# A change to a kernel

A Trainium2 kernel in Tile for eight cores. Each change is traced through the code before it is run; then its result is given, and at the end why.

## The inputs

From the reference program:

~~~python
kernel_name = 'mk_seq_postln_d1_jaxref_r4_233e1b'
_drawn_inputs = setup_float32
def setup_float32(seed: int=0):
    np.random.seed(seed)
    _w = jnp.asarray
    def _L0_attn_setup():
        import jax, jax.numpy as jnp
        import numpy as np
        D_MODEL = 512
        HEADS = 16
        HEAD_DIM = D_MODEL // HEADS
        key = jax.random.key(0)
        k1, k2, k3 = jax.random.split(key, 3)
        B, S = (1, 512)
        x = jax.random.normal(k1, (B, S, D_MODEL), dtype=jnp.float32)
        Wqkv_w = jax.random.normal(k2, (D_MODEL + 2 * HEAD_DIM, D_MODEL), dtype=jnp.float32) * D_MODEL ** (-0.5)
        Wqkv_b = jnp.zeros((D_MODEL + 2 * HEAD_DIM,), dtype=jnp.float32)
        out_w = jax.random.normal(k3, (D_MODEL, D_MODEL), dtype=jnp.float32) * D_MODEL ** (-0.5)
        out_b = jnp.zeros((D_MODEL,), dtype=jnp.float32)
        return {'x': x, 'Wqkv_w': Wqkv_w, 'Wqkv_b': Wqkv_b, 'out_w': out_w, 'out_b': out_b}
    _L0_attn_in = _L0_attn_setup()
    def _L0_ffn_setup():
        import jax, jax.numpy as jnp
        import numpy as np
        B, S, D, E, FF, TOPK = (4, 512, 512, 8, 128, 2)
        key = jax.random.key(0)
        k0, k1, k2, k3, k4 = jax.random.split(key, 5)
        x = jax.random.normal(k0, (B, S, D), dtype=jnp.float32)
        router_w = jax.random.normal(k1, (E, D), dtype=jnp.float32) * 0.02
        w1 = jax.random.normal(k2, (E, D, FF), dtype=jnp.float32) * 0.02
        w2 = jax.random.normal(k3, (E, FF, D), dtype=jnp.float32) * 0.02
        w3 = jax.random.normal(k4, (E, D, FF), dtype=jnp.float32) * 0.02
        return {'x': x, 'router_w': router_w, 'w1': w1, 'w2': w2, 'w3': w3}
    _L0_ffn_in = _L0_ffn_setup()
    _d = {'L0_attn_x': _L0_attn_in['x'], 'L0_attn_Wqkv_w': _L0_attn_in['Wqkv_w'], 'L0_attn_Wqkv_b': _L0_attn_in['Wqkv_b'], 'L0_attn_out_w': _L0_attn_in['out_w'], 'L0_attn_out_b': _L0_attn_in['out_b'], 'L0_ffn_router_w': _L0_ffn_in['router_w'], 'L0_ffn_w1': _L0_ffn_in['w1'], 'L0_ffn_w2': _L0_ffn_in['w2'], 'L0_ffn_w3': _L0_ffn_in['w3']}
    _x0 = _d['L0_attn_x']
    _d['L0_attn_x'] = jax.random.normal(jax.random.fold_in(jax.random.key(0), 1), (2, 2048, 512), dtype=_x0.dtype)
    del _x0
    return _d
def setup_float32(seed=0):
    import zlib
    import numpy as np
    out = dict(_drawn_inputs(seed))
    spreads = {'L0_attn_Wqkv_b': (0.0, 0.1), 'L0_attn_out_b': (0.0, 0.1)}
    factors = {'L0_ffn_router_w': 3.723, 'L0_ffn_w1': 3.29, 'L0_ffn_w2': 3.215, 'L0_ffn_w3': 3.214}
    for name, (base, spread) in spreads.items():
        noise = np.random.default_rng([zlib.crc32(name.encode()), seed]).standard_normal(out[name].shape)
        drawn = base * np.exp(spread * noise) if base else spread * noise
        out[name] = jnp.asarray(drawn.astype(out[name].dtype))
    for name, factor in factors.items():
        out[name] = (out[name] * factor).astype(out[name].dtype)
    return out
def setup_inputs():
    return {k: jnp.asarray(v).astype(jnp.bfloat16) for k, v in setup_float32(0).items()}
~~~

## The kernel

This version passes the check below. Parts that the changes do not touch are left out, as marked.

~~~python
from collections import deque
import numpy as np
import ml_dtypes
import concourse.bass as bass
import concourse.tile as tile
from concourse import mybir
from concourse.libnrt import PhysicalAddress, get_dma_mask_from_physical, logical_to_physical_core_id
F32 = mybir.dt.float32
F16 = mybir.dt.float16
BF = mybir.dt.bfloat16
ACTF = mybir.ActivationFunctionType
OP = mybir.AluOpType
SHIFT = 50.0
# ... lines 14 to 17 left out
WARM = 1.3
ET = mybir.EngineType
# ... lines 20 to 38 left out
def kernel(tc, ins, outs):
# ... lines 40 to 51 left out
    iota_dram = nc.inline_tensor(np.tile(np.arange(8, dtype=np.float32), (128, 1)), name="iota8")
    with (
# ... lines 54 to 68 stand in the diff
        goods = const([128, 8, 64], BF, "goods")
        unsafe = const([1, 1], mybir.dt.int32, "unsafe")
        recv = [const([128, 8, 512], BF, f"recv{s}") for s in range(4)]
        with tc.collective(
            replica_groups=[list(range(8))],
            shared_outs=[kvall[:], goods[:], slow_dram[:, :, :]] + [r[:] for r in recv],
            sems=7,
        ) as cc:
            pid_sp = nc.sync.partition_id()
            pid_v = nc.vector.partition_id()
            c_sp = nc.sync.snap(pid_sp % 4)
# ... lines 80 to 86 stand in the diff
            bq = const([128, 4], BF, "bq")
            mask = const([128, 32], BF, "mask")
            obb = const([128, 512], BF, "obb")
            own = const([128, 4, 512], BF, "own")
            rwn = const([8, 512], BF, "rwn")
            iota8 = const([128, 8], F32, "iota8")
# ... lines 93 to 98 stand in the diff
            nc.scalar.dma_start(bkv[:], bqkv[512:576].unsqueeze(0).broadcast_to([128, 64]))
            wq_v = wqkv[0:512, :].rearrange("(g p) d -> p g d", p=128)
            with tc.manual_schedule(engines={ET.SP}):
                for j in (0, 2):
                    nc.sync.dma_start(xt[:, j:j + 2, :], xv[bass.ds(c_sp, 1), :, j:j + 2, :].rearrange("o p j d -> (o p) j d"))
                nc.sync.dma_start(wqn[:, 0:2], wq_v[:, 0:2])
                with nc.allow_non_contiguous_dma(reason="small bias"):
                    nc.sync.dma_start(bq[:], bqkv[0:512].rearrange("(g p) -> p g", p=128))
                nc.sync.dma_start(wqn[:, 2:4], wq_v[:, 2:4])
                nc.sync.dma_start(mask[:], mask_dram[bass.ds(c_sp, 1)].rearrange("o p q -> (o p) q"))
            warm = const([128, 256], BF, "warm")
# ... lines 110 to 117 left out
            Vx = const([128, 4, 4, 33], F16, "Vx")
            nc.gpsimd.memset(Vx[:], 1.0)
# ... lines 120 to 129 stand in the diff
                n = 512 if dt == F32 else 1024
                free.rotate(-1)
# ... lines 132 to 152 left out
            def mtile(dt=F32):
                return psM.tile([128, 512 if dt == F32 else 1024], dt, name="M", tag="M")[:]
            accb = psA.tile([128, 512], F32, name="accb")
            cols = [0.0]
            def mm(o, lhsT, rhs, **kw):
                cols[0] += int(np.prod(o.shape[1:])) * lhsT.shape[0] / 128
                nc.tensor.matmul(o, lhsT=lhsT, rhs=rhs, **kw)
            def tp(o, i, ident):
                cols[0] += int(np.prod(o.shape[1:]))
                nc.tensor.transpose(o, i, ident)
            def keep_warm(n, o=None):
                for _ in range(n):
                    mm(accb[:, 264:512] if o is None else o[:, 0:248], lhsT=warm[:, 0:128], rhs=warm[:, 0:248], start=o is not None, stop=True, skip_group_check=True)
            man = tc.manual_schedule(engines={ET.PE, ET.Activation, ET.DVE})
            man.__enter__()
            nc.vector.memset(warm[:], 0.25)
            own_slot = [None] + [nc.vector.snap((pid_v // 4) * 4 + (pid_v + dl) % 4) for dl in range(1, 4)]
            early = const([128, 1], BF, "early")
# ... lines 171 to 179 stand in the diff
            nc.vector.tensor_copy(wkvT[:].rearrange("p k e -> p (k e)"), ps[:, 0:256])
            keep_warm(4)
            def halves(dst, src, g):
                if g % 2 == 0:
                    nc.scalar.copy(dst, src)
                else:
                    nc.vector.tensor_copy(dst, src)
# ... lines 187 to 199 left out
            for j in range(4):
                for k in range(4):
                    mm(pskv[:, j * 64:(j + 1) * 64], lhsT=xT[:, k, j * 128:(j + 1) * 128], rhs=wkvT[:, k, :],
                       start=(k == 0), stop=(k == 3), skip_group_check=True)
            nc.vector.tensor_tensor(
                kvn[:].rearrange("p (j e) -> p j e", j=4), pskv[:, 0:256].rearrange("p (j e) -> p j e", j=4),
                bkv[:].unsqueeze(1).broadcast_to([128, 4, 64]), op=OP.add)
            with tc.high_priority():
                cc.remote_dma_broadcast_einops(kvall[:], kvn[:], remote_sem=cc.sems[0], repeat="R p f -> S p R f")
            cc.wait_inc(cc.sems[0], 16, acquire=[kvall[:]])
            KT = const([128, 4, 512], F16, "KT")
            KM = const([128, 16, 128], F16, "KM")
            QT = const([128, 4, 512], F16, "QT")
# ... lines 213 to 219 stand in the diff
                nc.gpsimd.tensor_copy(Vx[:, dl, :, 0:32], kvr[:, :, 32:64])
            def build_k(dl, pst):
                for j in range(4):
                    mm(pst[:, j * 128:(j + 1) * 128], lhsT=kr[:, dl, j].rearrange("p r e -> p (r e)"),
                       rhs=ident16[:], start=True, stop=True, skip_group_check=True)
                inst = nc.vector.tensor_copy(KT[:, dl, :], pst)
                km[dl] = nc.gpsimd.tensor_copy(KM[:, :, 32 * dl:32 * dl + 32], KT[:, dl, :].rearrange("p (b i) -> p b i", i=32))
                return inst
# ... lines 228 to 231 left out
            def q_proj(s, g0, g1, ps):
                for g in range(g0, g1):
                    for k in range(4):
                        mm(ps[:, g * 128:(g + 1) * 128], lhsT=wqT[:, k, g * 128:(g + 1) * 128], rhs=xT[:, k, 128 * s:128 * s + 128],
                           start=(k == 0), stop=(k == 3), skip_group_check=True)
                nc.vector.tensor_tensor(
                    QT[:, g0:g1, 128 * s:128 * s + 128], ps[:, g0 * 128:g1 * 128].rearrange("p (g t) -> p g t", t=128),
                    bqf[:, g0:g1].unsqueeze(2).broadcast_to([128, g1 - g0, 128]), op=OP.add)
# ... lines 240 to 244 left out
            def remote_kv():
# ... lines 246 to 248 left out
            xb = const([128, 4, 512], F32, "xb")
            xb16 = const([128, 512], F16, "xb16")
            def early_loads():
                with tc.manual_schedule(engines={ET.SP}):
# ... lines 253 to 255 left out
                    nc.sync.dma_start(obb[:], ob[0:512].unsqueeze(0).broadcast_to([128, 512]))
                    nc.sync.dma_start(iota8[:], iota_dram[:, :])
                    nc.sync.dma_start(w1s[:], w1[:, :, :].rearrange("e (p k) f -> p e k f", k=4))
            def late_loads():
# ... lines 260 to 265 stand in the diff
                    for m in range(4):
                        mm(ps[32 * dl:32 * dl + 32, 128 * m:128 * m + 128], lhsT=ident16[:, 32 * m:32 * m + 32], rhs=Vx[:, dl, :, 0:32],
                           start=True, stop=True, skip_group_check=True)
                nc.vector.tensor_copy(VM[:, :, 0:32].rearrange("p (j m) e -> p m j e", m=4), ps.rearrange("p (m j e) -> p m j e", m=4, j=4))
            owT = const([128, 4, 512], BF, "owT")
            rwT = const([128, 4, 8], BF, "rwT")
            def prep_ow(g):
                def f():
                    ps = ctile(BF)
                    for k in range(4):
                        tp(ps[:, k * 128:(k + 1) * 128], own[:, k, g * 128:(g + 1) * 128], identb[:])
                    with tc.high_priority():
                        nc.vector.tensor_copy(owT[:, g, :], ps[:, 0:512])
                return f
            def prep_rw():
                ps = ctile(BF)
                for k in range(4):
# ... lines 283 to 309 stand in the diff
                nc.vector.tensor_scalar(rs[:], mv[:, 1:2], 1e-5, None, op0=OP.add)
                rs2 = wp.tile([128, 1], F32, name="rs2")
                nc.gpsimd.tensor_tensor(rs2[:], rs[:], mhalf[:], op=OP.pow)
                return rs2
            def normalize(dst, src, stats, then=None):
                mv = wp.tile([128, 2], F32, name="mv")
                nc.vector.bn_aggr(mv[:], stats[:])
                rs2 = rstd(mv)
                def scale():
                    nc.vector.tensor_scalar(dst, src, mv[:, 0:1], rs2[:], op0=OP.subtract, op1=OP.mult)
# ... lines 320 to 378 left out
            def down_mm(st, es, ps, hf, start):
                for e in es:
                    mm(ps, lhsT=st["h"][:, e, :], rhs=w2s[:, e, hf * 256:hf * 256 + 256], start=(start and e == es[0]), stop=True, skip_group_check=True)
            def half(hf):
                return slice(hf * 256, hf * 256 + 256)
            def post_steps(s, send=None):
                st = {}
                def s_ctx():
                    ps = ctile(F16)
                    ctx_t(st, s, 0, ps)
                    ctx_t(st, s, 1, ps)
# ... lines 390 to 408 stand in the diff
                        tp(ps[:, k * 128:(k + 1) * 128], st["x1"][:, bass.ds(k, 128, 4)], ident16[:])
                    st["x1T"] = wp.tile([128, 4, 128], F16, name="x1T")
                    with tc.high_priority():
                        nc.vector.tensor_copy(st["x1T"][:].rearrange("p k q -> p (k q)"), ps[:, 0:512])
                def s_router():
                    ps = ctile()
                    router_mm(st, ps)
                    with tc.high_priority():
# ... lines 417 to 424 stand in the diff
                            nc.vector.tensor_copy(x[:], ps)
                            st["u", eh] = silu_u(x[:])
# ... lines 427 to 434 stand in the diff
                            nc.vector.tensor_tensor(st["v", eh][:], st["u", eh][:], ps, op=OP.mult)
                        return evac
                    return f
                def s_gate():
                    ps = mtile(F16)
                    gate_tp(st, range(8), ps)
                    def evac():
                        for eh in range(2):
                            nc.vector.tensor_tensor(h_out(st, range(4 * eh, 4 * eh + 4)), st["v", eh][:], ps[:, eh * 512:(eh + 1) * 512], op=OP.mult)
                    return evac
                def s_down0():
                    st["ps"] = mtile()
                    for e in range(4):
                        mm(st["ps"], lhsT=st["h"][:, e, :], rhs=w2s[:, e, :], start=(e == 0), stop=True, skip_group_check=True)
                    second.append(s_down1)
# ... lines 450 to 456 stand in the diff
                        ("gate", "M", [("router", 3), ("up3b", 1)], s_gate), ("down", "M", [("gate", 1)], s_down0)]
            def flag_send():
                ge = wp.tile([128, 64], F32, name="ge")
                r = rec[:].rearrange("p s h -> p (s h)")
                nc.gpsimd.tensor_scalar(ge[:], r, REC_LO, None, op0=OP.is_ge)
                le = wp.tile([128, 64], F32, name="le")
                nc.gpsimd.tensor_scalar(le[:], r, REC_HI, None, op0=OP.is_le)
                nc.gpsimd.tensor_tensor(good[:], ge[:], le[:], op=OP.mult)
# ... lines 465 to 484 left out
            def normalize_halves(dst, o):
# ... lines 486 to 492 left out
                nc.vector.scalar_tensor_tensor(nmr[:], mv[:, 0:1], -1.0, rs[:], op0=OP.mult, op1=OP.mult)
                nc.scalar.activation(dst[:, half(1)], o[1], ACTF.Identity, bias=nmr[:], scale=rs[:])
                nc.vector.tensor_scalar(dst[:, half(0)], o[0], mv[:, 0:1], rs[:], op0=OP.subtract, op1=OP.mult)
            def tail():
                st = tst
                pt = sbank(F16)[:, 0]
                ctx_t(st, 3, 1, pt)
                nc.vector.tensor_copy(st["ctxT"][:, 2:4].rearrange("p g q -> p (g q)"), pt[:, 256:512])
                keep_warm(3)
                for hf in range(2):
# ... lines 503 to 509 stand in the diff
                    for k in (2 * p, 2 * p + 1):
                        tp(pt[:, (k % 2) * 128:(k % 2) * 128 + 128], st["x1"][:, bass.ds(k, 128, 4)], ident16[:])
# ... lines 512 to 515 left out
                pu = [mtile(), accb[:]]
# ... lines 517 to 541 left out
            def send(s):
                for arm in tc.SwitchCoreId([mybir.EngineType.Pool, mybir.EngineType.SP], n=NODE_CORES):
                    me = arm.logical % 8
                    dst = PhysicalAddress.from_phys(logical_to_physical_core_id(arm.logical - me), node_id=arm.node_id_4)
                    total = 0
                    for r in range(1, 8):
                        total += bin(get_dma_mask_from_physical(logical_to_physical_core_id(arm.logical - me + r), dst.phys)).count("1")
                    if me:
                        cc.remote_dma(recv[s][:, me, :], osb[:, s, :], remote_sem=cc.sems[1 + s], pid=dst.pnc, routing_id=dst.rid,
                                      dma_engine_mask=get_dma_mask_from_physical(arm.pa.phys, dst.phys))
                    else:
                        cc.wait_entry_barrier(synchronizes=[])
                        cc.wait_inc(cc.sems[1 + s], total, acquire=[recv[s][:]])
# ... lines 555 to 658 stand in the diff
                                        src[:, :, 0:32], rc.unsqueeze(2).broadcast_to([128, 8, 32]), op=OP.mult)
                if slow:
                    return
                if hh == 1 and s != 3:
                    add_bg(s, post_steps(s, send))
# ... lines 664 to 732 stand in the diff
            assert not steps
            man.__exit__(None, None, None)
            def slow_path():
                smask = pp.tile([128, 512], BF, name="smask", tag="P")
                nc.sync.dma_start(smask[:], smask_dram[bass.ds(c_sp, 1)].rearrange("o p q -> (o p) q"))
                onesk = warm[:, 0:128]
                nc.vector.memset(onesk, 1.0)
                negm = xt[:]
                nc.gpsimd.tensor_tensor(xb[:, 3, :], xt[:, 3, :], obb[:], op=OP.add)
                for s in range(4):
# ... lines 743 to 745 left out
                    for h in range(16):
# ... lines 747 to 755 left out
                        for p in range(2 if s else 0):
                            f = sbank()
                            for i in range(2):
                                mm(f[:, i, 0:128 * s], lhsT=q, rhs=KT[32 * r:32 * r + 32, 2 * p + i, 0:128 * s],
                                   start=True, stop=True, skip_group_check=True)
                            nc.vector.tensor_reduce(mx[:, h, p + 1:p + 2], f[:, :, 0:128 * s], axis=mybir.AxisListType.XY, op=OP.max)
                    m1 = wp.tile([128, 16], F32, name="m1")
                    nc.vector.tensor_reduce(m1[:], mx[:], axis=mybir.AxisListType.X, op=OP.max)
                    mw = pp.tile([128, 16, 32], BF, name="mw", tag="P")
                    nc.vector.tensor_scalar(mw[:], m1[:].unsqueeze(2).broadcast_to([128, 16, 32]), -1.0, None, op0=OP.mult)
                    ps = mtile(BF)
                    for g in range(4):
# ... lines 768 to 780 stand in the diff
                            evac()
                        if second:
                            second.pop()()()
                        run_all()
                inc = cc.remote_dma_broadcast_einops(slow_dram[:, :, :], osb[:].rearrange("p s d -> p (s d)"), remote_sem=cc.sems[6], repeat="R p f -> S R p f")
# ... lines 786 to 793 left out
~~~

## The check

Each version is built for the chip and then run in the instruction-level simulator with its race detector on. The run must end, and the outputs must be finite and agree with the reference within bounds. A version can fail by a data race, a semaphore race, a deadlock, NaN or inf, wrong values, a read of memory that it has not written, or a refusal by the build. The simulator fills memory that was never written with NaN and refuses most reads of bytes that still belong to an earlier tile. Tile gives a tile its slot at its first write; tiles of one tag take their slots in the order in which the code first writes them, while other ready work may be reordered; a deadlock over slots is found when the kernel is built.

## Change 1, to the kernel above

~~~diff
--- before.py
+++ after.py
@@ -54,15 +54,15 @@
         tc.tile_pool(name="const", bufs=1) as cp,
         tc.tile_pool(name="work", bufs=2) as wp,
         tc.tile_pool(name="moe", bufs=3) as mp,
-        tc.tile_pool(name="probs", bufs=8) as pp,
+        tc.tile_pool(name="probs", bufs=12) as pp,
         tc.tile_pool(name="psS0", bufs=1, space=PSUM) as psS0,
         tc.tile_pool(name="psS1", bufs=1, space=PSUM) as psS1,
         tc.tile_pool(name="psS2", bufs=1, space=PSUM) as psS2,
         tc.tile_pool(name="psA", bufs=1, space=PSUM) as psA,
         tc.tile_pool(name="psM", bufs=1, space=PSUM) as psM,
     ):
-        def const(shape, dt, name):
-            return cp.tile(shape, dt, name=name)
+        def const(shape, dt, name, **kw):
+            return cp.tile(shape, dt, name=name, **kw)
         kvn = const([128, 256], F16, "kvn")
         kvall = const([128, 8, 256], F16, "kvall")
         good = const([128, 64], BF, "good")
@@ -80,7 +80,7 @@
             xt = const([128, 4, 512], BF, "xt")
             xv = x[0].rearrange("(j p c) d -> c p j d", p=128, c=4)
             wkvn = const([64, 512], BF, "wkvn")
-            wqn = const([128, 4, 512], BF, "wqn")
+            wqn = const([128, 4, 512], BF, "wqn", tag="wqn_osb")
             identb = const([128, 128], BF, "identb")
             ident16 = const([128, 128], F16, "ident16")
             bkv = const([128, 64], BF, "bkv")
@@ -93,6 +93,7 @@
             w1s = const([128, 8, 4, 128], BF, "w1s")
             w3s = const([128, 8, 4, 128], BF, "w3s")
             w2s = const([128, 8, 512], BF, "w2s")
+            xT, wqT = w2s[:, 0:4], w2s[:, 4:8]
             nc.scalar.dma_start(identb[:], idb_dram[:, :])
             nc.scalar.dma_start(wkvn[:], wqkv[512:576, :])
             nc.scalar.dma_start(ident16[:], id16_dram[:, :])
@@ -120,10 +121,11 @@
             VM = const([128, 16, 33], F16, "VM")
             nc.gpsimd.memset(VM[:], 1.0)
             Pd = {}
-            for m in range(1, 4):
-                for a in range(6):
-                    t = const([128, 2, 2, 128], BF, f"Pd{m}_{a}")
-                    nc.gpsimd.memset(t[:, :, :, 0:32 * m], 0.0)
+            for m in range(4):
+                for a in range(4):
+                    t = const([128, 2, 4, 128], BF, f"Pd{m}_{a}")
+                    if m:
+                        nc.gpsimd.memset(t[:, :, :, 0:32 * m], 0.0)
                     Pd[m, a] = t
             free = deque([(psS0, "S0"), (psS1, "S1"), (psS2, "S2")])
             def sbank(dt=F32):
@@ -171,9 +173,7 @@
             nc.vector.tensor_copy(early[:], warm[:, bass.ds(own_slot[1], 1)])
             mm(accb[:], lhsT=warm[:, 0:128], rhs=warm[:].unsqueeze(1).broadcast_to([128, 2, 256]), start=True, stop=True, skip_group_check=True)
             keep_warm(NWARM)
-            xT = const([128, 4, 512], BF, "xT")
             wkvT = const([128, 4, 64], BF, "wkvT")
-            wqT = const([128, 4, 512], BF, "wqT")
             ps = mtile(BF)
             for k in range(4):
                 tp(ps[:, k * 64:(k + 1) * 64], wkvn[:, k * 128:(k + 1) * 128], identb[0:64, 0:64])
@@ -213,7 +213,7 @@
             bqf = const([128, 4], F32, "bqf")
             nc.vector.tensor_copy(bqf[:], bq[:])
             km = {}
-            kr = const([128, 4, 4, 4, 32], F16, "kr")
+            kr = const([128, 4, 4, 4, 32], F16, "kr", tag="kr_ctx")
             def repeat_k(dl, kv):
                 kvr = kv.rearrange("p (j e) -> p j e", j=4)
                 nc.vector.tensor_copy(kr[:, dl], kvr[:, :, 0:32].unsqueeze(2).broadcast_to([128, 4, 4, 32]))
@@ -260,6 +260,8 @@
                 with tc.manual_schedule(engines={ET.SP}):
                     d = nc.sync.dma_start(w3s[:], w3[:, :, :].rearrange("e (p k) f -> p e k f", k=4))
                     tc.add_manual_dep(d.ins, arrived[0].ins.name, mybir.DependencyInfo(mybir.DependencyClass.Sync, mybir.DependencyReason.DATA), reason="after the K/V exchange")
+            def w2_load():
+                with tc.manual_schedule(engines={ET.SP}):
                     nc.sync.dma_start(w2s[:], w2[:, :, :].rearrange("e p d -> p e d"))
             def build_vm(ps):
                 for dl in range(4):
@@ -283,27 +285,28 @@
                     tp(ps[:, k * 8:(k + 1) * 8], rwn[:, bass.ds(k, 128, 4)], identb[0:8, 0:8])
                 nc.vector.tensor_copy(rwT[:].rearrange("p k e -> p (k e)"), ps[:, 0:32])
             steps = []
+            log = []
             done = {}
             second = []
             now = [0]
             def add_bg(slot, new):
                 for name, kind, deps, fn in new:
                     steps.append(((slot, name), kind, [((slot, d), g) for d, g in deps], fn, now[0]))
-            def run_bg(kind):
-                for st in sorted(steps, key=lambda st: st[0][1] != "oproj"):
+            def run_bg(kind, tile_=None):
+                for st in sorted(steps, key=lambda st: (st[0][1] != "oproj", st[0][0])):
                     name, k, deps, fn, born = st
-                    if k in kind and now[0] > born and all(d in done and now[0] - done[d] >= g for d, g in deps):
+                    if k in kind and (tile_ is None or name[1] in ("up1a", "up1b", "up3a", "up3b", "oproj")) and now[0] > born and all(d in done and now[0] - done[d] >= g for d, g in deps):
                         steps.remove(st)
                         done[name] = now[0]
-                        return fn() or (lambda: None)
+                        log.append((now[0], *name))
+                        return (fn(tile_) if tile_ else fn()) or (lambda: None)
                 return None
             def ctile(dt=F32):
                 t = sbank(dt)[:, 0]
                 free.rotate(1)
                 return t
             rec = const([128, 4, 16], F32, "rec")
-            ctx = const([128, 4, 512], F16, "ctx")
-            osb = const([128, 4, 512], BF, "osb")
+            osb = const([128, 4, 512], BF, "osb", tag="wqn_osb")
             out_v = out.rearrange("b (s p c) d -> b s p c d", s=4, p=128, c=4)
             def rstd(mv):
                 rs = wp.tile([128, 1], F32, name="rs")
@@ -390,19 +393,19 @@
                     st["ctxT"] = wp.tile([128, 4, 128], F16, name="ctxT")
                     with tc.high_priority():
                         nc.vector.tensor_copy(st["ctxT"][:].rearrange("p g q -> p (g q)"), ps[:, 0:512])
-                def residual(ps, name, res, dst, then=None):
-                    y = wp.tile([128, 512], F32, name=name)
+                def residual(ps, res, dst, then=None):
+                    y = wp.tile([128, 512], F32, name="y")
                     with tc.high_priority():
                         nc.vector.tensor_tensor(y[:], ps, res, op=OP.add)
                     stats = wp.tile([128, 1, 6], F32, name="stats")
                     nc.vector.bn_stats(stats[:, 0, :], y[:])
                     normalize(dst, y[:], stats, then)
-                def s_oproj():
-                    ps = mtile()
+                def s_oproj(tile_=mtile):
+                    ps = tile_()
                     for g in range(4):
                         mm(ps, lhsT=st["ctxT"][:, g, :], rhs=owT[:, g, :], start=(g == 0), stop=(g == 3))
-                    st["x1"] = wp.tile([128, 512], F16, name="x1")
-                    return lambda: residual(ps, "y", xb[:, s, :], st["x1"][:])
+                    st["x1"] = wp.tile([128, 512], F16, name="x1", bufs=3)
+                    return lambda: residual(ps, xb[:, s, :], st["x1"][:])
                 def s_x1t():
                     ps = ctile(F16)
                     for k in range(4):
@@ -417,8 +420,8 @@
                         sc = router_copy(ps)
                     router_top2(st, sc, nc.gpsimd)
                 def s_up1(eh):
-                    def f():
-                        ps = mtile()
+                    def f(tile_=mtile):
+                        ps = tile_()
                         up_mm(st, w1s, range(4 * eh, 4 * eh + 4), ps)
                         def evac():
                             x = mp.tile([128, 512], BF, name="xup")
@@ -427,8 +430,8 @@
                         return evac
                     return f
                 def s_up3(eh):
-                    def f():
-                        ps = mtile()
+                    def f(tile_=mtile):
+                        ps = tile_()
                         up_mm(st, w3s, range(4 * eh, 4 * eh + 4), ps)
                         def evac():
                             st["v", eh] = mp.tile([128, 512], BF, name="v")
@@ -450,7 +453,7 @@
                 def s_down1():
                     for e in range(4, 8):
                         mm(st["ps"], lhsT=st["h"][:, e, :], rhs=w2s[:, e, :], start=False, stop=True, skip_group_check=True)
-                    return lambda: residual(st["ps"], "y2", st["x1"][:], osb[:, s, :], (lambda: send(s)) if send else None)
+                    return lambda: residual(st["ps"], st["x1"][:], osb[:, s, :], (lambda: send(s)) if send else None)
                 return [("ctx", "C", [], s_ctx), ("oproj", "M", [("ctx", 1)], s_oproj), ("x1t", "C", [("oproj", 3)], s_x1t),
                         ("router", "C", [("x1t", 1)], s_router), ("up1a", "M", [("x1t", 1)], s_up1(0)), ("up1b", "M", [("up1a", 1)], s_up1(1)),
                         ("up3a", "M", [("up1a", 2)], s_up3(0)), ("up3b", "M", [("up1b", 2), ("up3a", 1)], s_up3(1)),
@@ -503,7 +506,7 @@
                     for g in (2, 3):
                         mm(st["o"][hf], lhsT=st["ctxT"][:, g, :], rhs=owT[:, g, half(hf)], start=False, stop=True, skip_group_check=True)
                 keep_warm(17)
-                st["x1"] = wp.tile([128, 512], F16, name="x1")
+                st["x1"] = wp.tile([128, 512], F16, name="x1", bufs=3)
                 normalize_halves(st["x1"], st["o"])
                 st["x1T"] = wp.tile([128, 4, 128], F16, name="x1T")
                 for p, pt in enumerate([mtile(F16), sbank(F16)[:, 0]]):
@@ -555,104 +558,116 @@
                         nc.sync.dma_start(out_v[0, s, :, 0, :], osb[:, s, :])
                         nc.sync.dma_start(out_v[0, s, :, 1:4, :], recv[s][:, 1:4, :])
                         nc.sync.dma_start(out_v[1, s, :, :, :], recv[s][:, 4:8, :])
-            def width(kb):
-                return 128 - 32 * kb[2] if kb[0] == "d" else 128
-            def segment(s, hh, kbs, part, merge):
-                gl, cur, off = [], [], 0
-                for kb in kbs:
-                    if off + 2 * width(kb) > 512:
-                        gl.append(cur)
-                        cur, off = [], 0
-                    cur.append(kb)
-                    off += 2 * width(kb)
-                gl.append(cur)
-                return [dict(s=s, hh=hh, kbs=g, first=i == 0, last=i == len(gl) - 1, part=part, merge=merge) for i, g in enumerate(gl)]
-            parts = {(2, 0): [("f", 0, 0), ("f", 1, 0)], (2, 1): [("f", 0, 0), ("f", 1, 0)], (3, 0): [("f", 0, 0), ("f", 1, 0)],
-                     (1, 0): [("f", 0, dl) for dl in range(4)]}
+            def width(m):
+                return 128 - 32 * m
+            def item_cols(it):
+                return 256 if it[0] == "f" else 4 * width(it[2])
+            def full(s, hh):
+                return [("f", s, hh, j, dl) for dl in range(4) for j in range(s)]
+            def pack(items):
+                res, cur = [], []
+                for it in items:
+                    if sum(map(item_cols, cur)) + item_cols(it) > 512:
+                        res.append(cur)
+                        cur = []
+                    cur.append(it)
+                return [sorted(g, key=lambda it: it[0] != "f") for g in res + [cur]]
+            parts = {(2, 0): full(2, 0)[:2], (2, 1): full(2, 1)[:2], (3, 0): full(3, 0)[:2], (1, 0): full(1, 0)}
             part_no = {p: i for i, p in enumerate(parts)}
-            seq = []
-            for (s, hh), kbs in parts.items():
-                seq += segment(s, hh, kbs, True, False)
-            for s in (0, 1, 2, 3):
-                for hh in range(2):
-                    f = [("f", j, dl) for dl in range(4) for j in range(s)]
-                    f = [kb for kb in f if kb not in parts.get((s, hh), [])]
-                    d = [("d", s, m) for m in range(4)]
-                    kbs = d[:2] + f[:1] + d[2:] + f[1:] if s >= 2 else f + d
-                    seq += segment(s, hh, kbs, False, (s, hh) in parts)
+            items = [it for p in parts.values() for it in p]
+            items += [("D", 0, 0), ("D", 0, 1), ("D", 0, 3), ("D", 0, 2), ("D", 1, 2), ("D", 1, 0), ("D", 1, 1), ("D", 1, 3)] + full(1, 1)
+            rest = {(s, hh): [it for it in full(s, hh) if it not in parts.get((s, hh), [])] for s in range(4) for hh in range(2)}
+            f2, f3 = (rest[s, 0] + rest[s, 1] for s in (2, 3))
+            items += [("D", 2, 0), ("D", 2, 1), ("D", 2, 3), ("D", 2, 2)] + f2 + f3[:1]
+            items += [("D", 3, 0), ("D", 3, 1), ("D", 3, 3), ("D", 3, 2)] + f3[1:]
+            groups = pack(items)
+            def segments(items, part):
+                res = {}
+                for it in items:
+                    for hh in range(2):
+                        if it[0] == "D":
+                            res.setdefault((it[1], hh), []).append(("d", it[1], hh, it[2]))
+                        elif it[2] == hh:
+                            res.setdefault((it[1], hh), []).append(it)
+                return deque((key, op, i == 0, i == len(res[key]) - 1, part) for key in sorted(res, key=lambda k: (list(parts).index(k) if part else k))
+                             for i, op in enumerate(res[key]))
+            n_part = sum(map(len, parts.values()))
+            avq = segments(items[:n_part], True) + segments(items[n_part:], False)
+            probs = {}
+            ctx = const([128, 4, 512], F16, "ctx", tag="kr_ctx")
             pacc = const([128, 4, 264], F32, "pacc")
-            def kT_ap(kb, r):
-                if kb[0] == "f":
-                    return KT[32 * r:32 * r + 32, kb[2], 128 * kb[1]:128 * kb[1] + 128]
-                return KM[32 * r:32 * r + 32, 4 * kb[1] + kb[2], :]
-            def scores(u, warm_n=0, negmax=None):
-                s, hh = u["s"], u["hh"]
+            def kT_ap(it, r):
+                if it[0] == "f":
+                    return KT[32 * r:32 * r + 32, it[4], 128 * it[3]:128 * it[3] + 128]
+                return KM[32 * r:32 * r + 32, 4 * it[1] + it[2], :]
+            def scores(its, negmax=None):
                 tiles = [sbank(), sbank()]
-                for _ in range(warm_n):
-                    mm(tiles[0][:, 0, 0:256], lhsT=warm[:, 0:128], rhs=warm[:], start=True, stop=True, skip_group_check=True)
                 off = 0
-                for kb in u["kbs"]:
-                    w = width(kb)
-                    for r2 in range(2):
-                        for ch in range(2):
-                            r = 2 * ch + r2
-                            mm(tiles[ch][:, r2, off:off + 2 * w], lhsT=kT_ap(kb, r),
-                                             rhs=QT[32 * r:32 * r + 32, 2 * hh:2 * hh + 2, 128 * s + 128 - w:128 * s + 128],
-                                             start=True, stop=True, skip_group_check=True)
-                            if negmax:
-                                mm(tiles[ch][:, r2, off:off + 2 * w], lhsT=negmax[0][32 * r:32 * r + 1, :],
-                                   rhs=negmax[1][32 * r:32 * r + 1, 2 * hh:2 * hh + 2, 128 * s + 128 - w:128 * s + 128],
-                                   start=False, stop=True, skip_group_check=True)
-                    off += 2 * w
+                for it in its:
+                    s = it[1]
+                    for hh in (0, 1) if it[0] == "D" else (it[2],):
+                        w = width(it[2]) if it[0] == "D" else 128
+                        for r2 in range(2):
+                            for ch in range(2):
+                                r = 2 * ch + r2
+                                mm(tiles[ch][:, r2, off:off + 2 * w], lhsT=kT_ap(it, r),
+                                   rhs=QT[32 * r:32 * r + 32, 2 * hh:2 * hh + 2, 128 * s + 128 - w:128 * s + 128],
+                                   start=True, stop=True, skip_group_check=True)
+                                if negmax:
+                                    mm(tiles[ch][:, r2, off:off + 2 * w], lhsT=negmax[0][32 * r:32 * r + 1, :],
+                                       rhs=negmax[1][32 * r:32 * r + 1, 2 * hh:2 * hh + 2, 128 * s + 128 - w:128 * s + 128],
+                                       start=False, stop=True, skip_group_check=True)
+                        off += 2 * w
                 return tiles
             cnt = {}
-            def exps(u, tile_, shift=SHIFT):
-                kbs, res, off = u["kbs"], [], 0
-                nf = 0
-                while nf < len(kbs) and kbs[nf][0] == "f":
-                    nf += 1
+            def exps(n, its, ch, tile_, shift=SHIFT):
+                nf = sum(it[0] == "f" for it in its)
                 if nf:
                     P = pp.tile([128, 2, nf, 2, 128], BF, name=f"P{nf}", tag="P")
                     nc.scalar.activation(P[:].rearrange("p r k g q -> p r (k g q)"), tile_[:, :, 0:256 * nf], ACTF.Exp, bias=-shift, scale=SCALE)
-                    res = [P[:, :, i] for i in range(nf)]
-                    off = 256 * nf
-                for kb in kbs[nf:]:
-                    w, m = width(kb), kb[2]
-                    if m == 0:
-                        P = pp.tile([128, 2, 2, 128], BF, name="Pm0", tag="P")
-                    else:
-                        n = cnt.get(m, 0)
-                        cnt[m] = n + 1
-                        P = Pd[m, n % 6]
-                    src = tile_[:, :, off:off + 2 * w].rearrange("p r (g q) -> p r g q", g=2)
+                    for i, it in enumerate(its[:nf]):
+                        probs[it, ch] = n, P[:, :, i]
+                off = 256 * nf
+                for it in its[nf:]:
+                    _, s, m = it
+                    w = width(m)
+                    a = cnt.get(m, 0)
+                    cnt[m] = a + 1
+                    P = Pd[m, a % 4]
+                    src = tile_[:, :, off:off + 4 * w].rearrange("p r (g q) -> p r g q", g=4)
                     nc.scalar.activation(P[:, :, :, 128 - w:128], src, ACTF.Exp, bias=-shift, scale=SCALE)
                     nc.gpsimd.tensor_tensor(P[:, :, :, 32 * m:32 * m + 32], P[:, :, :, 32 * m:32 * m + 32],
-                                            mask[:].unsqueeze(1).unsqueeze(1).broadcast_to([128, 2, 2, 32]), op=OP.mult)
-                    off += 2 * w
-                    res.append(P[:])
-                return res
-            def av(u, ch, P, slow=False):
-                acc = accb[:, 0:264].rearrange("p (h e) -> p h e", h=8)
-                for i, kb in enumerate(u["kbs"]):
-                    v = Vx[:, kb[2], kb[1], :] if kb[0] == "f" else VM[:, 4 * kb[1] + kb[2], :]
-                    for r2 in range(2):
-                        for g in range(2):
-                            h = 4 * g + 2 * ch + r2
-                            mm(acc[:, h, :], lhsT=P[i][:, r2, g, :], rhs=v,
-                                             start=(u["first"] and i == 0 and ch == 0 and r2 == 0 and g == 0),
-                                             stop=True, skip_group_check=True)
-                if not (u["last"] and ch == 1):
-                    return
-                s, hh = u["s"], u["hh"]
-                if u["part"]:
-                    with tc.high_priority():
-                        nc.vector.tensor_copy(pacc[:, part_no[s, hh], :], accb[:, 0:264])
+                                            mask[:].unsqueeze(1).unsqueeze(1).broadcast_to([128, 2, 4, 32]), op=OP.mult)
+                    off += 4 * w
+                    for hh in range(2):
+                        probs[("d", s, hh, m), ch] = n, P[:, :, 2 * hh:2 * hh + 2]
+            acc = accb[:, 0:264].rearrange("p (h e) -> p h e", h=8)
+            def av(queue, n, budget, lag=2):
+                while queue and budget:
+                    (s, hh), op, first, last, part = queue[0]
+                    if (op, 1) not in probs or n - probs[op, 1][0] < (lag if op[0] == "d" else 1):
+                        return 0, False
+                    queue.popleft()
+                    budget -= 1
+                    v = Vx[:, op[4], op[3], :] if op[0] == "f" else VM[:, 4 * s + op[3], :]
+                    for ch in range(2):
+                        _, P = probs.pop((op, ch))
+                        for r2 in range(2):
+                            for g in range(2):
+                                mm(acc[:, 4 * g + 2 * ch + r2, :], lhsT=P[:, r2, g, :], rhs=v,
+                                   start=(first and ch == 0 and r2 == 0 and g == 0), stop=True, skip_group_check=True)
+                    if last:
+                        end_segment(s, hh, part, queue is not avq)
+                        return budget, True
+                return budget, False
+            def end_segment(s, hh, part, slow):
+                if part:
+                    nc.vector.tensor_copy(pacc[:, part_no[s, hh], :], accb[:, 0:264])
                     return
                 src = acc
-                if u["merge"]:
+                if (s, hh) in parts and not slow:
                     src = wp.tile([128, 8, 33], F32, name="accs")
-                    with tc.high_priority():
-                        nc.vector.tensor_tensor(src[:], acc, pacc[:, part_no[s, hh], :].rearrange("p (h e) -> p h e", h=8), op=OP.add)
+                    nc.vector.tensor_tensor(src[:], acc, pacc[:, part_no[s, hh], :].rearrange("p (h e) -> p h e", h=8), op=OP.add)
                 rc = rec[:, s, 8 * hh:8 * hh + 8]
                 nc.vector.reciprocal(rc, src[:, :, 32])
                 nc.vector.tensor_tensor(ctx[:, s, 256 * hh:256 * hh + 256].rearrange("p (h d) -> p h d", h=8),
@@ -664,69 +679,66 @@
                 if hh == 0 and s == 3:
                     add_bg(3, [("ctx", "C", [], tail_ctx0)])
             cols[0], need = 0, 2500
-            tiles = scores(seq[0])
+            tiles = scores(groups[0])
             late = {0: [remote_kv, lambda: q_proj(1, 0, 2, mtile())], 1: [lambda: build_k(2, mtile())], 2: [lambda: q_proj(0, 0, 2, mtile())],
-                    3: [lambda: build_vm(mtile())], 4: [lambda: q_proj(0, 2, 4, mtile())], 6: [lambda: q_proj(1, 2, 4, mtile())],
-                    8: [lambda: q_proj(3, 2, 4, mtile())]}
+                    3: [lambda: q_proj(0, 2, 4, mtile())], 4: [lambda: build_vm(mtile())], 5: [lambda: q_proj(1, 2, 4, mtile())],
+                    7: [lambda: q_proj(3, 2, 4, mtile()), w2_load]}
             soon = {1: [lambda: build_k(1, mtile())], 2: [lambda: build_k(3, mtile())]}
             early_loads()
-            def act_time(n):
-                kbs = seq[min(n, len(seq) - 1)]["kbs"]
-                return 0.06 * (len(kbs) - (kbs[0][0] == kbs[-1][0] == "f")) + 0.42 * sum(width(kb) for kb in kbs) / 128
-            def long_enough(n):
-                return act_time(n) + 2 * act_time(n + 1) > 0.5
-            prev = None
-            for n, u in enumerate(seq):
+            for n, u in enumerate(groups):
                 run_next()
-                P0 = exps(u, tiles[0])
-                P1 = exps(u, tiles[1])
+                for ch in range(2):
+                    exps(n, u, ch, tiles[ch])
                 flush()
                 if n == 0:
                     q_proj(2, 2, 4, mtile())
-                if n + 1 < len(seq):
-                    tiles = scores(seq[n + 1])
+                if n + 1 < len(groups):
+                    tiles = scores(groups[n + 1])
                     for f in soon.get(n, []):
                         f()
-                if prev:
-                    av(prev[0], 0, prev[1])
-                    av(prev[0], 1, prev[2])
+                left, ended = av(avq, n, 3)
                 for f in late.get(n, []):
                     f()
                 if n == 4:
                     late_loads()
                     add_bg(9, [(f"ow{g}", "C", [], prep_ow(g)) for g in range(4)] + [("rw", "C", [], prep_rw)])
-                if 4 <= n < 8:
-                    j = n - 4
-                    nc.vector.tensor_tensor(xb[:, j, :] if j < 3 else xb16[:], xt[:, j, :], obb[:], op=OP.add)
                 old = len(scales)
                 evac = None
                 if second:
                     evac = second.pop()()
-                elif long_enough(n):
+                else:
                     evac = run_bg("M")
-                if long_enough(n):
-                    run_bg("C")
+                extra = None
+                if not run_bg("C") and n % 3 == 0 and n > 11:
+                    extra = run_bg("M", ctile)
                 if evac:
                     evac()
-                if n < len(seq) - 2:
+                if extra:
+                    extra()
+                if 4 <= n < 8:
+                    j = n - 4
+                    nc.vector.tensor_tensor(xb[:, j, :] if j < 3 else xb16[:], xt[:, j, :], obb[:], op=OP.add)
+                if ended:
+                    left, ended = av(avq, n, left)
+                if n < len(groups) - 2:
                     run_scales(old)
                     short = max(0, int(np.ceil((need - cols[0]) / 248)))
-                    keep_warm(short, mtile() if short and prev and prev[0]["last"] and not second else None)
-                    need = max(need, cols[0] - 600) + max(2300, WARM * sum(4 * 2 * width(kb) / 1.2 for kb in seq[n + 1]["kbs"]))
+                    keep_warm(short, mtile() if short and ended and not second else None)
+                    need = max(need, cols[0] - 600) + 2300
                 now[0] += 1
-                prev = (u, P0, P1)
             def fill():
                 now[0] += 9
                 run_all()
                 evac = second.pop()() if second else run_bg("MC")
                 if evac:
                     evac()
-            print("left", [x[0] for x in steps], len(seq))
+            print("bg", log)
+            print("left", [x[0] for x in steps], len(groups), len(avq))
             while steps or second:
                 fill()
             tail_pre()
-            av(prev[0], 0, prev[1])
-            av(prev[0], 1, prev[2])
+            while avq:
+                av(avq, 99, 9)
             run_all()
             flag_send()
             tail()
@@ -768,13 +780,14 @@
                         tp(ps[:, 128 * g:128 * g + 128], mw[:, 4 * g:4 * g + 4, :].rearrange("p r e -> p (r e)"), identb[:])
                     nc.vector.tensor_copy(negm[:, :, 128 * s:128 * s + 128], ps[:, 0:512].rearrange("p (g q) -> p g q", g=4))
                 for s in range(4):
-                    for hh in range(2):
-                        kbs = [("f", j, dl) for dl in range(4) for j in range(s)] + [("d", s, m) for m in range(4)]
-                        for u in segment(s, hh, kbs, False, False):
-                            t = scores(u, 0, (onesk, negm))
-                            ps = [exps(u, t[ch], 0.0) for ch in range(2)]
-                            for ch in range(2):
-                                av(u, ch, ps[ch], True)
+                    items = [("D", s, m) for m in (0, 1, 3, 2)] + full(s, 0) + full(s, 1)
+                    queue = segments(items, False)
+                    for its in pack(items):
+                        t = scores(its, (onesk, negm))
+                        for ch in range(2):
+                            exps(0, its, ch, t[ch], 0.0)
+                        while av(queue, 9, 9)[1]:
+                            pass
                     for _, _, _, fn in post_steps(s):
                         evac = fn()
                         if evac:
~~~

### Trace

1. Hunks in diff order.
 - `probs` goes from 8 to 12 buffers, and `const` passes keywords through.
 - `wqn` and `osb` share tag `wqn_osb`; `kr` and `ctx` share `kr_ctx`.
 - `xT` and `wqT` become the halves of `w2s`, and the w2 load moves to a `w2_load` called at n=7.
 - `Pd` becomes 4 m × 4 copies of [128,2,4,128].
 - `run_bg` gets slot order and an optional PSUM tile; `residual` uses one name `y`; `x1` has 3 buffers.
 - Segments become packed groups with an AV queue (`avq`, `probs`). The main loop, the drain and the slow path follow.

2. Groups. `parts` gives 2+2+2+4 = 10 items of 256 columns, so g0..g4. Then D00 (512) is g5, D01+D03 (384+128) g6, D02+D12 g7, D10 g8, D11+D13 g9, and full(1,1) g10, g11. D20 is g12, D21+D23 g13, D22 with f2[0] g14, and the other 11 f2 with f3[0] g15..g20. D30 is g21, D31+D33 g22, D32+f3[1] g23, and the last 20 f3 g24..g33. That makes 34 groups, each at most 512 columns, one bank per (ch, r2).

3. Do `scores` and `exps` agree on offsets? `pack` sorts f first, and both walk that order. A D item writes hh0 then hh1, each 2w columns; `exps` reads `off:off + 4 * w` with g=4, and hands `P[:, :, 2 * hh:2 * hh + 2]` to `("d", s, hh, m)`. They match. For m=0 the whole tile is written; otherwise columns 0:32m come from the memset and the rest from Exp, so nothing is read unwritten.

4. Are QT and K ready? `scores(groups[n + 1])` precedes `late` of n. D00 is scored at n=4; `q_proj(0,...)` ran at n=2 and n=3. D12 (g7) is scored at n=6, and `q_proj(1, 2, 4)` ran at n=5. g3 (dl 0,1) at n=2 follows `build_k(1)` of n=1; g4 at n=3 follows `build_k(2)` and `build_k(3)`. g21 at n=20 follows `q_proj(3, 2, 4)` of n=7. `build_vm` moves to n=4, and the first D read of `VM` comes at n=7. The early projections of s=2 and s=3 hh0 are in omitted lines; g0..g2 have the same contents as the old first three units.

5. The AV queue by hand, budget 3, lag 1 for f and 2 for d.
 - n=1, 2, 3: two ops each, ending the three short parts. n=4: two; n=5: two, ending part (1,0).
 - n=7: d00. n=8: d01, d03. n=9: d02 ends (0,0), then d00, d01 of hh1. n=10 ends (0,1) and takes d12; n=11 ends (1,0).
 - n=12..14: (1,1), then d20. n=18 ends (2,0); n=21 ends (2,1) and takes f3[0]. n=23 d30, n=24 d31, d33, n=28 ends (3,0).
 - n=33 leaves f3[20], f3[21]; `av(avq, 99, 9)` takes them.

6. Can a `Pd` copy be overwritten before its read? Each D item uses two of four copies per m, so s=2 reuses those of s=0, at n=12..14, except for m=2: g7 holds D02 and D12 together, so D22 at n=14 reuses one copy of each, and d12 is last read at n=12. The last s=0 read is at n=10. s=3 reuses those of s=1 at n=21..23 (for m=2 one of s=0 and one of s=1), and the last s=1 read is d13 at n=13. The order of `avq`, the budget of 3 ops and the distance between the groups give this order; `if (op, 1) not in probs or n - probs[op, 1][0] < ...` only keeps each read from coming before its own `exps`; Tile adds the waits.

7. Can the `P` slots deadlock, with ACT waiting on an AV that PE issues later? The largest backlogs are at n=20 (g18, g19, g20) and n=30 (g28, g29, g30), 6 tiles each against 12 slots. No wait cycle forms.

8. `accb`: segments run one after another, and `start` is set on the first matmul only. By the Trainium skill's PSUM page, that clears the written bits of the whole bank, so the other columns overwrite once and then add. The `keep_warm` columns 264:512 are never read as AV sums. `end_segment` copies out before the next segment's matmuls, and Tile orders that pair.

9. `w2s` as `xT`/`wqT`. At n=7 `q_proj` stands before `w2_load` in one list, and no later printed call of `q_proj` exists. The first reader of w2 as weights must come later. Steps for slot 0 are added at n=10: ctx at 11, oproj 12, x1t 15, router and up1a 16, up1b 17, up3a 18 (extra), up3b 19, gate 20, down 21. So w2 is read at n=21, after the load, and Tile holds the DMA until the q_proj reads end.

10. Shared tags. `kr` (4096 B) is last read in the printed code by `build_k(3)` at n=2; `ctx` (4096 B) is first written at n=9. `wqn`'s transposes precede the loop (omitted, but `q_proj` needs them); `osb` is first written after the residual of n=22. Neither takes a slot before its predecessor's last visible reader.

11. Does the new slot sort push `ow`/`rw` (slot 9) behind oproj, which has no dependency on them? They are born at n=4 and run one per trip at n=5..9. Slot 0 appears at n=10. Closed by the unconditional `run_bg("C")`.

12. `y` has 2 slots for both residuals; these fall at n=12, 18, 22, 24, 29 and then in the drain. `scales` is run by omitted code, but `run_scales(old)` on the next trip separates even 22 from 24. `x1`: x1_0 lives 12..22, x1_1 18..29, x1_2 from 24 on, so three overlap near n=22 to 24 at most; the tail's takes the first slot again. `x1T` with 2: uses 15..19, 21..26, 27..33 do not collide.

13. Extra PSUM tile: `ctile` takes the next of the three pools and rotates back; `extra` runs only if no C step ran. Its `extra()` evacuates before the next `scores`. At n=18 that is up3a0 beside oproj1, at n=24 up1b1 beside oproj2. `mtile` is held by down from n=21 to 22 and 28 to 29; `not second` keeps `keep_warm` off it.

14. Slow path: `av(queue, 9, 9)` passes n=9, so 9-0 meets the lag. At s=3, f11 of hh0 arrives with f12; the loop ends hh0 and then takes d×4 and f12. Each s drains fully, so two `Pd` copies per m suffice. `queue is not avq` skips merge and `add_bg`.

15. Space: Pd +14336, probs +8192, x1 +1024; minus 8192 (`xT`, `wqT`), 4096, 4096 and 4096 (`y2`): +3072 B per partition. The total cannot be formed because several pools' tiles are omitted.

16. Operands: Pool's mask multiply touches only SBUF, with shapes [128,2,4,32] on all sides; Exp reads PSUM with three free dims as the old diagonal did. `xb` is added by n=7, before the read at n=12.

17. No step leads to a failure. The riskiest access is the w2 load over `xT`/`wqT`, closed by `7: [lambda: q_proj(3, 2, 4, mtile()), w2_load]` with down at n=21. Residual doubt is the unformed space total and the omitted helpers. The forecast is that the version passes.

Verdict before the run: it passes the check (chance of passing: 82 in 100).

### Result

The version passed the check.

## Why change 1 passed

A near version deadlocked:

~~~text
concourse.bass_interp.DeadlockException: Deadlock detected!
Tile x1_1633 (needed by I-1679, InstTensorScalarPtr from kernel.py::318) is waiting for a slot of tag 'x1' (without tag= or offset=, a tile's tag is its name) of pool 'work' (bufs=2); all of that tag's slots are held by x1_1070, x1_1216.
Tile M_1770 (needed by I-1771, InstMatmult from kernel.py::161) is waiting for a slot of tag 'M' (without tag= or offset=, a tile's tag is its name) of pool 'psM' (bufs=1); all of that tag's slots are held by M_1674.
If the tiles on a line above must be live at the same time, raise bufs= for their tag or give some of them another tag.
[cut]
~~~

From that version to this one (the hunks that bear on the fault; 6 others are left out):

~~~diff
--- before.py
+++ after.py
@@ -290,11 +293,12 @@
                 for name, kind, deps, fn in new:
                     steps.append(((slot, name), kind, [((slot, d), g) for d, g in deps], fn, now[0]))
-            def run_bg(kind):
-                for st in sorted(steps, key=lambda st: st[0][1] != "oproj"):
+            def run_bg(kind, tile_=None):
+                for st in sorted(steps, key=lambda st: (st[0][1] != "oproj", st[0][0])):
                     name, k, deps, fn, born = st
-                    if k in kind and now[0] > born and all(d in done and now[0] - done[d] >= g for d, g in deps):
+                    if k in kind and (tile_ is None or name[1] in ("up1a", "up1b", "up3a", "up3b", "oproj")) and now[0] > born and all(d in done and now[0] - done[d] >= g for d, g in deps):
                         steps.remove(st)
                         done[name] = now[0]
-                        return fn() or (lambda: None)
+                        log.append((now[0], *name))
+                        return (fn(tile_) if tile_ else fn()) or (lambda: None)
                 return None
             def ctile(dt=F32):
@@ -397,9 +401,9 @@
                     nc.vector.bn_stats(stats[:, 0, :], y[:])
                     normalize(dst, y[:], stats, then)
-                def s_oproj():
-                    ps = mtile()
+                def s_oproj(tile_=mtile):
+                    ps = tile_()
                     for g in range(4):
                         mm(ps, lhsT=st["ctxT"][:, g, :], rhs=owT[:, g, :], start=(g == 0), stop=(g == 3))
-                    st["x1"] = wp.tile([128, 512], F16, name="x1")
+                    st["x1"] = wp.tile([128, 512], F16, name="x1", bufs=3)
                     return lambda: residual(ps, xb[:, s, :], st["x1"][:])
                 def s_x1t():
@@ -427,6 +431,6 @@
                     return f
                 def s_up3(eh):
-                    def f():
-                        ps = mtile()
+                    def f(tile_=mtile):
+                        ps = tile_()
                         up_mm(st, w3s, range(4 * eh, 4 * eh + 4), ps)
                         def evac():
@@ -503,5 +507,5 @@
                         mm(st["o"][hf], lhsT=st["ctxT"][:, g, :], rhs=owT[:, g, half(hf)], start=False, stop=True, skip_group_check=True)
                 keep_warm(17)
-                st["x1"] = wp.tile([128, 512], F16, name="x1")
+                st["x1"] = wp.tile([128, 512], F16, name="x1", bufs=3)
                 normalize_halves(st["x1"], st["o"])
                 st["x1T"] = wp.tile([128, 4, 128], F16, name="x1T")
@@ -569,8 +573,8 @@
                     cur.append(it)
                 return [sorted(g, key=lambda it: it[0] != "f") for g in res + [cur]]
-            parts = {(2, 0): full(2, 0)[:2], (2, 1): full(2, 1)[:2], (3, 0): full(3, 0)[:2], (1, 0): full(1, 0), (1, 1): full(1, 1)}
+            parts = {(2, 0): full(2, 0)[:2], (2, 1): full(2, 1)[:2], (3, 0): full(3, 0)[:2], (1, 0): full(1, 0)}
             part_no = {p: i for i, p in enumerate(parts)}
             items = [it for p in parts.values() for it in p]
-            items += [("D", 0, 0), ("D", 0, 1), ("D", 0, 3), ("D", 0, 2), ("D", 1, 2), ("D", 1, 0), ("D", 1, 1), ("D", 1, 3)]
+            items += [("D", 0, 0), ("D", 0, 1), ("D", 0, 3), ("D", 0, 2), ("D", 1, 2), ("D", 1, 0), ("D", 1, 1), ("D", 1, 3)] + full(1, 1)
             rest = {(s, hh): [it for it in full(s, hh) if it not in parts.get((s, hh), [])] for s in range(4) for hh in range(2)}
             f2, f3 = (rest[s, 0] + rest[s, 1] for s in (2, 3))
@@ -705,7 +709,11 @@
                 else:
                     evac = run_bg("M")
-                run_bg("C")
+                extra = None
+                if not run_bg("C") and n % 3 == 0 and n > 11:
+                    extra = run_bg("M", ctile)
                 if evac:
                     evac()
+                if extra:
+                    extra()
                 if 4 <= n < 8:
                     j = n - 4
~~~

The tightest place is tag `x1`. `oproj` of slot s creates it, and its last reader is the residual in `s_down1`. `run_bg` puts every `oproj` first, so a later slot's `x1` can be wanted while an older `down` still waits.

The near version had two slots and `full(1, 1)` in `parts`. Counted from its lines, slot 0 enters at n=12, `gate` runs at 22, slot 2's `oproj` goes ahead at 23, `down` of slot 0 follows at 24 and its `s_down1` at 25. The third normalize, I-1679, then waits on DVE for x1_1070 or x1_1216. Likely M_1674 is that `down` tile: its evacuation stands behind I-1679 in the manually scheduled DVE order, yet contains the read that frees x1_1070. M_1770 waits behind M_1674. This pairing is inferred; the message gives the waits and holders.

Here `bufs=3` gives the third tile its own slot. The order is also eased: slot 0 enters at n=10, `up3a` runs as the extra step at 18, `down` at 21, and `s_down1` reads the old `x1` at 22, before slot 2's `oproj` at 24. By that count two slots might suffice here; not run. The message shows the tile waiting for a free slot of its tag; that a tile takes its slot at its first write is stated under the check.

On a chip. No chip run of this version is shown, and a pass in the simulator leaves that open.

The trace in hindsight. The forecast was right. Step 12 decided the real risk: its intervals for `x1` (12..22, 18..29, from 24) recount correctly and fit three slots. One conclusion there is false: "so three overlap near n=22 to 24 at most". By those same intervals x1_0 is last read at 22 and x1_2 is written no earlier than 24, so at most two overlap. Step 7 has the right peak, 6 tiles, but it is not reached at n=20 and n=30 alone: n=16, 17, 19, 25, 26 and 31 reach it too, still within 12 slots. The trace did not ask what `oproj` priority does to an older slot's `down`. Step 17 named the w2 load as riskiest; step 9 closes it. The build and run settle the space total of step 15. Steps 4 and 10 rested partly on omitted lines, as did the `scales` order in step 12.

To carry over. When background steps are reordered with one kind given priority, list for each tag the trip of first write and of last read per slot, and check that no blocked write stands, on its in-order engine, ahead of the read that frees its slot.
